# A change to a kernel

A Trainium2 kernel in raw Bass. Each change is traced through the code before it is run; then its result is given, and at the end why.

## The inputs

From the reference program:

~~~python
kernel_name = 'mk_gnn_preln_d4_gnn_r32_7e4ca6'
~~~

The reference program's inputs, by name, type and shape:

~~~text
x: float32 [3125, 256]
src: int32 [53125]
dst: int32 [53125]
edge_type_8: int32 [53125]
edge_weight: float32 [53125]
L0_gnn_w_self: float32 [256, 256]
L0_gnn_w_neigh: float32 [256, 256]
L1_gnn_W1: float32 [256, 128]
L1_gnn_b1: float32 [128]
L1_gnn_W2: float32 [128, 256]
L1_gnn_b2: float32 [256]
L2_gnn_W: float32 [256, 256]
L2_gnn_b: float32 [256]
L3_gnn_W0: float32 [8, 256, 256]
L3_gnn_b0: float32 [256]
L3_gnn_W1: float32 [8, 256, 256]
L3_gnn_b1: float32 [256]
~~~

## The kernel

This version passes the check below. Parts that the changes do not touch are left out, as marked.

~~~python
from contextlib import ExitStack
import numpy as np
import concourse.bass as bass
from concourse import mybir
F32 = mybir.dt.float32
BF16 = mybir.dt.bfloat16
I32 = mybir.dt.int32
U32 = mybir.dt.uint32
ALU = mybir.AluOpType
ACT = mybir.ActivationFunctionType
AXX = mybir.AxisListType.X
P = 128
# ... lines 13 to 15 left out
PAD_DST = 4095.0
class Steps:
    def __init__(self, eng, sem, per, t):
        self.eng, self.sem, self.per, self.t, self.k = eng, sem, per, t, 0
# ... lines 20 to 25 left out
def build_gnn(nc, x, src, dst, edge_type, edge_weight, w_self, w_neigh, gcn_w1, gcn_b1, gcn_w2,
              gcn_b2, hop_w, hop_b, rel_w0, rel_b0, rel_w1, rel_b1, out):
    N, D = x.shape
    E = src.shape[0]
    HID = gcn_w1.shape[1]
    REL = rel_w0.shape[0]
    TILES = -(-N // P)
    LAST = N - (TILES - 1) * P
    NPAD = TILES * P
    CHUNKS = -(-E // P)
    QUAD = 4
    QUADS = CHUNKS // QUAD
    VISITS = QUADS + TILES - 1
    KB = D // P
    BUCKETS = TILES + 1
    QP, QB = 104, 4
    F = QB * P
    GRING = 32
# ... lines 44 to 47 left out
    BOUNDS = P - 1
    TSHIFT = 7
    assert QP * QB == CHUNKS and CHUNKS % GRING == 0 and GRING == 2 * STAGE
    assert D == 256 and HID == P and E < CHUNKS * P and 1 << TSHIFT == P
    LOADED = [(lo, min(lo + 8, TILES - 1)) for lo in range(0, TILES - 1, 8)] + [(TILES - 1, TILES)]
    NORMED = LOADED[:-2] + [(LOADED[-2][0], TILES)]
    TAIL = E - (CHUNKS - 1) * P
    BCK = TILES + 1
    SLOTS = P * TILES * BCK
    HALF = 13
# ... lines 58 to 63 stand in the diff
    def groups_until(h):
        return (h // 2) * PER_TILE + (h % 2) * len(GROUPS[0])
# ... lines 66 to 71 left out
    with ExitStack() as ctx:
        def sb(name, shape, dt=F32):
            return ctx.enter_context(nc.sbuf_tensor(name, shape, dt))
        def psum(name, shape):
            return ctx.enter_context(nc.psum_tensor(name, shape, F32))
        def sem(name):
            return ctx.enter_context(nc.semaphore(name))
# ... lines 79 to 81 left out
        sorted_dram = dram("edges_sorted", (CHUNKS * P, 4))
# ... lines 83 to 87 left out
        t_sb = sb("t_sb", [P, TILES * D])
        gathered = sb("gathered", [P, GRING * D])
        stream = sb("stream", [P, 2, TILES * P])
        onehot = sb("onehot", [P, 2 * QUAD, P])
        iota = sb("iota", [P, P])
        tilebase = sb("tilebase", [P, BUCKETS])
        edges = sb("edges", [P, CHUNKS, 4])
        recs = sb("recs", [P, RECS, BCK, 4])
        local = sb("local", [P, 2, 2, BCK])
        pos_u = sb("pos_u", [P, CHUNKS], U32)
# ... lines 98 to 104 stand in the diff
        hdinv = sb("hdinv", [P, TILES])
        ident = sb("ident", [P, P])
        lower = sb("lower", [P, P])
        ones = sb("ones", [P, P])
        eps = sb("eps", [P, 1])
        wself_t = sb("wself_t", [P, KB, D])
        wneigh_t = sb("wneigh_t", [P, KB, D])
        hopw_t = sb("hopw_t", [P, KB, D])
# ... lines 113 to 130 left out
        drops = sb("drops", [P, 8])
        flag = sb("flag", [P, 1], I32)
# ... lines 133 to 163 stand in the diff
        c_block = t_sb[:, LANE:2 * LANE]
# ... lines 165 to 174 left out
        tot, base, totals = (scratch(32)[:, 0:BUCKETS] for _ in range(3))
        ends = [scratch(32 + BUCKETS) for _ in range(2)]
        agg = [psum("agg0", [P, 512]), psum("agg1", [P, 512])]
        turn_ps = psum("turn_ps", [P, 2 * KB, P])
# ... lines 179 to 187 stand in the diff
        s_x = sem("x_loaded")
        s_edge = sem("edges_loaded")
        s_w = sem("weights_loaded")
        s_wrel = [sem("rel_w0_loaded"), sem("rel_w1_loaded")]
        s_fill = sem("memory_filled")
# ... lines 193 to 211 stand in the diff
        s_scat = [sem(f"quad_of_rows_moved{k}") for k in range(GQ)]
# ... lines 213 to 219 left out
        s_wt = sem("weight_turned")
        s_wtc = sem("weight_turned_copied")
# ... lines 222 to 227 left out
        s_drops = sem("drops_counted")
        s_dropmm = sem("drops_summed")
        s_flag = sem("flag_ready")
        s_sorted = sem("records_sorted")
        s_scat_stage = sem("scatter_stage_filled")
        s_bounds = sem("bounds_ready")
        s_srt = sem("sorted_reloaded")
# ... lines 235 to 244 left out
        c_stored = [sem(f"count_half_stored{j}") for j in range(2)]
# ... lines 246 to 279 left out
        sage = product + norm + second + ("square_ready", "length_ready", "degree_ready", "degree_root",
                                          "product2_ready", "product2_free")
# ... lines 282 to 359 left out
        def relation_rows(n, t):
            last = TILES - (4 if n == "hop2" else 2)
# ... lines 362 to 374 left out
        def _(sp):
            def load_x(done):
                for k, (lo, hi) in enumerate(LOADED[:-1]):
                    sp.dma_start(x_sb[:, lo * D:hi * D].rearrange("p (t d) -> p t d", d=D),
# ... lines 379 to 390 stand in the diff
            sp.dma_start(w1_sb[:], gcn_w1.rearrange("(k p) o -> p k o", p=P)).then_inc(s_w, 16)
# ... lines 392 to 396 left out
            sp.wait_ge(s_bounds, 1)
            for i in range(TILES + 1):
                if i < TILES:
                    last = sp.value_load(bounds[BOUNDS:P, i + 1:i + 2], min_val=0, max_val=QUADS - 1)
                    sp.wait_ge(scat_landed, last + 1)
# ... lines 402 to 406 left out
                if i >= 1:
                    t = i - 1
                    for part in range(2):
                        for at in range(groups_until(2 * t + part + 1))[-2:]:
                            who, done = evicted_by(at)
                            sp.wait_ge(evicted[who], done)
                        sp.dma_start(dense(w_dram, t, part), half(t, part)).then_inc(w_stored[t % 2][part], 16)
                        lo, hi = PARTS[part]
                        sp.dma_start(dense(c_dram, t, part), c_block[:, lo * P:hi * P]).then_inc(c_stored[part], 16)
# ... lines 416 to 421 left out
            sp.wait_ge(s_flag, 1)
            with sp.If(irregular(sp) > 0):
                for part in range(2):
                    sp.wait_ge(c_stored[part], 16 * TILES)
                    for k in range(2):
                        sp.wait_ge(w_stored[k][part], 16 * ((TILES + 1 - k) // 2))
                sp.wait_ge(g_clear, 1)
# ... lines 429 to 438 stand in the diff
                        if t >= 1:
# ... lines 440 to 442 left out
            for k, n in enumerate(DENSE):
                of = c_dram if n in ("gcn1", "gcn2") else w_dram
                for t in range(TILES):
                    at = TILES * (k + 1) + t
                    for part in range(2):
                        if n == "gcn1":
                            sp.wait_ge(c_stored[part], 16 * (t + 1))
# ... lines 450 to 452 left out
                        sp.dma_start(half(at, part), dense(of, t, part)).then_inc(s_stream[at % 2][part], 16)
                if n == "gcn1":
                    load_relations(rel_w0, rel_b0, s_wrel[0])
            for pi, n in enumerate(RELS):
# ... lines 457 to 460 left out
                for q in range(QUADS):
                    sp.wait_ge(s_scat[q % GQ], (q // GQ + (pi + 1) * ROUNDS + 1) * (16 * QUAD))
                    sp.sem_inc(quad_landed, 1)
# ... lines 464 to 499 stand in the diff
                    pool.indirect_dma_start(
                        recs_dram, bass.IndirectOffsetOnAxis(ap=pos_u[0:rows, c:c + 1], axis=0),
                        edges[0:rows, c, :], None).then_inc(s_scat[q % GQ], 16)
                if q >= 2:
                    pool.wait_ge(s_scat[(q - 2) % GQ], ((q - 2) // GQ + 1) * 16 * QUAD)
                    pool.sem_inc(scat_landed, 1)
            for q in range(QUADS - 2, QUADS):
                pool.wait_ge(s_scat[q % GQ], (q // GQ + 1) * 16 * QUAD)
                pool.sem_inc(scat_landed, 1)
            pool.wait_ge(s_flag, 1)
            with pool.If(irregular(pool) > 0):
                pool.wait_ge(s_sort_pos, 1)
                with pool.Fori(0, BLOCKS) as r:
                    nc.gpsimd.tensor_copy(stage_idx[:], sort_pos[:, bass.ds(r * STAGE, STAGE)]
                                          ).then_inc(s_scat_stage, 1)
                    nc.gpsimd.tensor_copy(stage_rec[:].rearrange("p (c f) -> p c f", f=4),
                                          edges[:, bass.ds(r * STAGE, STAGE), :]).then_inc(s_scat_stage, 1)
# ... lines 517 to 527 left out
            for pi, n in enumerate(RELS):
                for g in range(REL // 2):
                    pool.wait_ge(pair_stored[g], 16 * TILES * (pi + 1) + 1)
                for c in range(CHUNKS):
                    slot = c % GRING
                    if c % QUAD == 0:
                        pool.wait_ge(quad_free, pi * (QUADS - 1) + c // QUAD + 1)
                    pool.indirect_dma_start(
                        gathered[:, slot * D:(slot + 1) * D], None, tables[n],
                        bass.IndirectOffsetOnAxis(ap=idx_rel[:, c:c + 1], axis=0)
                    ).then_inc(s_scat[slot // QUAD], 16)
        @block.tensor
# ... lines 540 to 546 stand in the diff
                        pe.wait_ge(s_edgef, first + b - 1)
                    for f in range(4):
# ... lines 549 to 571 stand in the diff
                    pe.wait_ge(s_wtc, k)
                for m in range(KB):
                    for j in range(KB):
                        mm = pe.transpose(turn_ps[:, j * KB + m, :],
# ... lines 576 to 584 stand in the diff
                    mm = pe.transpose(turn_ps[:, k, :], r, ident[:])
                mm.then_inc(S[n, "rows_turned"], 1)
            def turn_normed(n, t, b):
# ... lines 588 to 592 left out
                for k in range(KB):
                    mm = pe.transpose(normed_ps[n][:, k, :], normed[:, b, k * P:(k + 1) * P], ident[:])
                mm.then_inc(S[n, "normed_turned"], 1)
            def product(to, rows_t, blocks, done):
                for k, w in enumerate(blocks):
                    mm = pe.matmul(to, rows_t[:, k, :], w, start=(k == 0), stop=(k == len(blocks) - 1))
                mm.then_inc(done, 1)
# ... lines 600 to 619 left out
            pe.sem_inc(S["sage", "product2_free"], 1)
            pe.sem_inc(S["sage", "product_free"], 1)
            pe.sem_inc(S["sage", "rows_turned"], 1)
            pe.sem_inc(S["sage", "normed_turned"], 2)
# ... lines 624 to 660 left out
            for i in range(2 * (TILES - 1) + 9):
# ... lines 662 to 670 left out
                if i % 2:
# ... lines 672 to 675 left out
                    if 0 <= (i - 7) // 2 < TILES:
                        turn_normed("sage", (i - 7) // 2, ((i - 7) // 2) % 2)
                else:
                    if 0 <= (i - 8) // 2 < TILES:
# ... lines 680 to 685 stand in the diff
                pe.sem_inc(g_acc_free, 1)
# ... lines 687 to 695 stand in the diff
                        pe.wait_ge(g_ready, 1)
                        pe.sem_clear(g_ready)
                        pe.matmul(agg[0][:, 0:2 * P], src_hot[:, 0, 0, :],
                                  pair_hot[:, 0, 0, :, :].rearrange("p k d -> p (k d)"),
                                  start=first and k == 0, stop=True, skip_group_check=True)
                        pe.matmul(agg[1][:, 0:1], pair_hot[:, 0, 0, 1, :], ones[:, 0:1], start=first and k == 0,
                                  stop=True, skip_group_check=True).then_inc(g_free, 1)
# ... lines 703 to 766 left out
            def visits_of(n):
# ... lines 768 to 770 left out
                def group(q, t, b, half_, first=False):
                    u = q + t
                    pe.wait_ge(quad_landed, q + (quads0 + 1))
                    for k in range(QUAD):
# ... lines 775 to 781 left out
                        elif k == 0 and not first:
                            mm.then_inc(quad_free, 1)
# ... lines 784 to 792 left out
            for n in RELS:
# ... lines 794 to 796 left out
                    pe.sem_inc(S[n, "rows_turned"], 1)
# ... lines 798 to 825 stand in the diff
                               turn_ps[:].rearrange("p k o -> p (k o)")).then_inc(s_wtc, 1)
            for k, (lo, hi) in enumerate(NORMED):
                act.wait_ge(s_mv, hi)
                nc.scalar.activation(rstd_all[:, lo:hi], mv_all[:, lo:hi, 1], ACT.Sqrt, bias=eps[:]).then_inc(s_std, 1)
                act.wait_ge(s_rstd, 2 * (k + 1))
                for t in range(lo, hi):
                    nc.scalar.activation(ht(t), xt(t), ACT.Relu, scale=rstd_all[:, t:t + 1],
                                         bias=shift_all[:, t:t + 1]).then_inc(s_scaled, 1)
            for g in range(REL // 2):
                act.sem_inc(pair_stored[g], 1)
            def copy_turned(n, blocks, t):
                act.wait_ge(S[n, "rows_turned"], count(n, t) + 2)
                nc.scalar.copy(turned[:, 0:blocks, :].rearrange("p k o -> p (k o)"),
                               turn_ps[:, 0:blocks, :].rearrange("p k o -> p (k o)")
                               ).then_inc(S[n, "turned_copied"], 1)
            def copy_normed(n, t):
                act.wait_ge(S[n, "normed_turned"], count(n, t) + 3)
                nc.scalar.copy(normed_t[:], normed_ps[n][:, 0:KB, :]).then_inc(S[n, "normed_copied"], 1)
# ... lines 844 to 977 left out
        def _(dve):
            prep = Steps(dve, s_prep, 0, 0)
            def stats(k):
                lo, hi = NORMED[k]
                for t in range(lo, hi):
                    nc.vector.bn_stats(bn_all[:, t, :], xt(t)).then_inc(s_bn, 1)
                dve.wait_ge(s_bn, hi)
                for t in range(lo, hi):
                    nc.vector.bn_aggr(mv_all[:, t, :], bn_all[:, t, :]).then_inc(s_mv, 1)
            def scales(k):
                lo, hi = NORMED[k]
                dve.wait_ge(s_std, k + 1)
                nc.vector.reciprocal(rstd_all[:, lo:hi], rstd_all[:, lo:hi]).then_inc(s_rstd, 1)
# ... lines 991 to 1086 stand in the diff
                nc.vector.bn_aggr(small[:, 0, 0:2], bnst[:]).then_inc(S[n, "var_ready"], 1)
            def norm_rows(n, step, t, rows, to):
# ... lines 1089 to 1100 left out
            def relations(n, t):
                rows, shared = relation_rows(n, t)
                for g in range(REL // 2):
# ... lines 1104 to 1106 left out
                    nc.vector.tensor_tensor(rows[:, 2 * g:2 * g + 2, :], y_ps[g][:], relb_sb[:], ALU.add
                                            ).then_inc(S[n, "y_added"], 1)
            def sage_degrees(n, t):
# ... lines 1110 to 1115 stand in the diff
                dve.sem_inc(S[n, "degree_ready"], 1)
            def sage_update(n, t):
# ... lines 1118 to 1166 left out
            def evict(h, group):
# ... lines 1168 to 1170 left out
                if group < 2:
# ... lines 1172 to 1174 left out
                    if t >= 1:
                        dve.wait_ge(c_stored[part], 16 * t)
# ... lines 1177 to 1183 left out
            for i in range(2 * (TILES - 1) + 9):
# ... lines 1185 to 1187 left out
                if i % 2 == 0:
                    if 0 <= (i - 4) // 2 < TILES:
                        sage_degrees("sage", (i - 4) // 2)
                    if 0 <= (i - 6) // 2 < TILES:
# ... lines 1192 to 1197 stand in the diff
                    if ahead and group == 1:
                        onehots(i + 1, "dst")
# ... lines 1200 to 1211 left out
            def bucket_ends(sums_):
# ... lines 1213 to 1215 left out
                for j in range(5):
# ... lines 1217 to 1224 stand in the diff
                dve.wait_ge(s_totmm, 1)
                end = bucket_ends(prod[:, 0:BUCKETS])
                prep(nc.vector.tensor_copy(totals, prod[:, 0:BUCKETS]))
# ... lines 1228 to 1232 left out
                with dve.Fori(0, BUCKETS) as t:
# ... lines 1234 to 1239 left out
                    step(nc.vector.scalar_tensor_tensor(mask, scan[1][:, 256:], base[:, bass.ds(t, 1)], mask,
                                                        ALU.add, ALU.mult))
                    step(nc.vector.tensor_tensor(pos, pos, mask, ALU.add))
                    step.close()
# ... lines 1244 to 1250 stand in the diff
                            edge = edges[:, bass.ds(q * QUAD + k, 1), :].rearrange("p c f -> p (c f)")
# ... lines 1252 to 1255 left out
                            nc.vector.tensor_scalar(pair_hot[:, 0, 0, 1, :], iota[:], tilebase[:, bass.ds(t, 1)],
                                                    edge[:, 1:2], ALU.add, ALU.is_equal).then_inc(g_cnt, 1)
                            dve.wait_ge(g_cnt, 1)
                            dve.sem_clear(g_cnt)
                            nc.vector.tensor_scalar(pair_hot[:, 0, 0, 0, :], pair_hot[:, 0, 0, 1, :], edge[:, 2:3],
                                                    None, ALU.mult).then_inc(g_ready, 1)
# ... lines 1262 to 1403 left out
~~~

## The check

Each version is built for the chip and then run in the instruction-level simulator with its race detector on. The run must end, and the outputs must be finite and agree with the reference within bounds. A version can fail by a data race, a semaphore race, a deadlock, NaN or inf, wrong values, a read of memory that it has not written, or a refusal by the build. The simulator fills memory that was never written with NaN and refuses most reads of bytes that still belong to an earlier tile.

## Change 1, to the kernel above

~~~diff
--- before.py
+++ after.py
@@ -58,6 +58,9 @@
     PARTS = ((0, HALF), (HALF, TILES))
     HALVES = 2 * TILES
     RECS = 3
+    GR = 16
+    RANKED = CHUNKS // GR
+    COLS = GR * TILES
     BANKS = 3
     GROUPS = [[list(range(a, min(a + 2, hi))) for a in range(lo, hi, 2)] for lo, hi in PARTS]
     PER_TILE = sum(len(g) for g in GROUPS)
@@ -98,7 +101,9 @@
         idx_rel = sb("idx_rel", [P, CHUNKS], U32)
         stage_idx = sb("stage_idx", [P, STAGE], U32)
         stage_rec = sb("stage_rec", [P, STAGE * 4])
-        tails = sb("tails", [P, QB, TILES])
+        carry = sb("carry", [P, 2, TILES])
+        lower_b = sb("lower_b", [P, P], BF16)
+        ones_b = sb("ones_b", [P, P], BF16)
         bounds = sb("bounds", [P, TILES + 1], I32)
         degc = sb("degc", [P, TILES])
         dinv = sb("dinv", [P, TILES, 2])
@@ -133,31 +138,26 @@
         post2n = sb("post2n", [P, D])
         flat_i = gathered[0:QP, 0:3 * F].bitcast(I32)
         flat_w = gathered[0:QP, 3 * F:4 * F]
-        flat_next = gathered[0:QP, 4 * F:5 * F].bitcast(I32)
-        flat_f = gathered[0:QP, 5 * F:9 * F]
-        flat_s = gathered[0:QP, 9 * F:13 * F]
-        place = gathered[0:QP, 9 * F:10 * F]
-        stays = gathered[0:QP, 10 * F:11 * F]
-        rank, carried, beyond, over = (gathered[0:QP, 11 * F + k * P:11 * F + (k + 1) * P] for k in range(4))
-        spill, limit = (gathered[0:QP, 12 * F + k * P:12 * F + (k + 1) * P] for k in range(2))
-        drop = gathered[0:QP, 13 * F:14 * F]
-        tile_of = gathered[0:QP, 13 * F:14 * F].bitcast(I32)
-        src_tile = gathered[0:QP, 14 * F:15 * F]
-        dst_tile = gathered[0:QP, 15 * F:16 * F]
+        flat_f = gathered[0:QP, 4 * F:7 * F]
+        tile_of = gathered[0:QP, 7 * F:9 * F].bitcast(I32)
+        flat_tile = gathered[0:QP, 9 * F:11 * F]
+        row_next = gathered[0:QP, 11 * F:11 * F + 2].bitcast(I32)
+        ended = gathered[0:QP, 11 * F + 32:11 * F + 32 + TILES]
+        drop = gathered[0:QP, 12 * F:13 * F]
+        flat_s = gathered[0:QP, 4 * F:8 * F]
         LANE = TILES * P
-        hits = t_sb[0:QP, 0:LANE]
-        runs = t_sb[0:QP, LANE:2 * LANE]
-        reset = stream[0:QP, 0, :]
-        picked = stream[0:QP, 1, :]
+        hot_src = t_sb[:, 0:CHUNKS * TILES // 2].bitcast(BF16).rearrange("p (c s) -> p c s", s=TILES)
+        picked = stream[:, 0, 0:2 * COLS].rearrange("p (k n) -> p k n", k=2)
+        number = stream[:, 1, 0:2 * GR]
+        number_i = stream[:, 1, 32:32 + 2 * GR].bitcast(I32)
+        number_l = stream[:, 1, 64:64 + 2 * GR].bitcast(I32)
+        spill = stream[:, 1, 96:96 + 2 * GR]
+        lies = stream[:, 1, 128:128 + 2 * GR]
         relw_flat = relw[:].rearrange("p k r d -> p (k r d)")
         empty = relw_flat[:, 0:TILES * BCK * 4]
         G0 = TILES * BCK * 4
-        goes_on = [relw_flat[0:QP, G0 + a:G0 + a + (QB - b) * QP]
-                   for b, a in enumerate((0, 4 * QP, 7 * QP, 9 * QP))]
-        first_diag = [relw_flat[0:QP, G0 + (10 + b) * QP:G0 + (11 + b) * QP] for b in range(QB)]
+        src_tile, first_slot, spills = (relw_flat[:, G0 + k * CHUNKS:G0 + (k + 1) * CHUNKS] for k in range(3))
         wraw = y_sb[:].rearrange("p r d -> p (r d)")
-        near_within = t_sb[:, 0:TILES * QUADS // 2].bitcast(BF16).rearrange("p (t q) -> p t q", t=TILES)
-        groups = t_sb[:, 3 * F:3 * F + TILES]
         pair_hot = gathered[:, 0:2 * 14 * 2 * P].rearrange("p (s b k d) -> p s b k d", s=2, b=14, k=2)
         src_hot = relw_flat[:, 0:2 * 14 * P].rearrange("p (s b d) -> p s b d", s=2, b=14)
         hot_sum = relw_flat[:, 2 * 14 * P:2 * 14 * P + 4 * P].rearrange("p (k d) -> p k d", k=4)
@@ -179,9 +179,10 @@
         prod = psum("prod", [P, 512])
         y_ps = [psum(f"y{g}", [P, 2, D]) for g in range(REL // 2)]
         prod2 = y_ps[0][:, 1, 0:HID]
-        row_ps = prod[0:QP, 0:QB * QP]
-        pos_ps = y_ps[2][:].rearrange("p a b -> p (a b)")
-        carry_ps = y_ps[3][:].rearrange("p a b -> p (a b)")[0:QP, 0:QB * TILES]
+        tiles_ps = [agg[k][:, 0:QB * QP] for k in range(2)]
+        rank_ps = [y_ps[2 + k][:].rearrange("p a b -> p (a b)") for k in range(2)]
+        ends_ps = prod[:, 0:TILES]
+        drops_ps = y_ps[1][:, 0, 0:1]
         built_ps = y_ps[1:]
         normed_ps = {"sage": y_ps[0][:].rearrange("p a (b c) -> p (a b) c", c=P), "hop2": turn_ps}
         normed_ps["sage2"] = normed_ps["sage"]
@@ -193,19 +194,20 @@
         s_pad = sem("padding_ready")
         s_const = sem("constants_made")
         s_prep = sem("prep_dve_steps")
+        s_src = sem("sources_loaded")
+        s_dst = sem("destinations_loaded")
+        s_next = sem("next_rows_loaded")
+        s_tile = sem("flat_tiles_ready")
+        s_tile_t = sem("flat_tiles_turned")
         s_flat = sem("flat_fields_ready")
         s_flat_t = sem("flat_fields_turned")
         s_edgef = sem("edge_fields_copied")
-        s_stays = sem("run_marks_ready")
-        s_reset = sem("run_marks_spread")
-        s_reset_free = sem("run_marks_used")
-        s_diag = sem("first_tiles_on_diagonal")
-        s_rows = sem("first_tiles_in_rows")
-        s_goes = sem("runs_compared")
-        s_tails = sem("run_tails_counted")
-        s_carry = sem("run_carries_summed")
-        s_place = sem("places_ready")
-        s_place_t = sem("places_turned")
+        s_ended = sem("row_ends_compared")
+        s_endmm = sem("row_ends_counted")
+        s_hot = sem("source_tile_onehots_ready")
+        s_ranked = sem("groups_numbered")
+        s_carry = sem("counts_carried")
+        s_picked = sem("numbers_picked")
         s_pos = sem("positions_ready")
         s_prefill = sem("buckets_emptied")
         s_empty = sem("empty_records_made")
@@ -379,12 +381,23 @@
                                  x[lo * P:hi * P].rearrange("(t p) d -> p t d", p=P)).then_inc(done, 16)
             def load_last(done):
                 sp.dma_start(x_sb[0:LAST, (TILES - 1) * D:TILES * D], x[(TILES - 1) * P:N]).then_inc(done, 16)
-            load_x(s_x)
+            def load_edges(a, to, done):
+                sp.dma_start(to[0:QP - 1, :], a[0:(QP - 1) * F].rearrange("(q e) -> q e", e=F)).then_inc(done, 16)
+                sp.dma_start(to[QP - 1:QP, 0:E - (QP - 1) * F],
+                             a[(QP - 1) * F:E].rearrange("(q e) -> q e", q=1)).then_inc(done, 16)
             sp.wait_ge(s_pad, 1)
-            load_last(s_x)
+            load_edges(src, flat_i[:, 0:F], s_src)
+            load_edges(dst, flat_i[:, F:2 * F], s_dst)
+            load_edges(edge_type, flat_i[:, 2 * F:3 * F], s_edge)
+            load_edges(edge_weight, flat_w, s_edge)
+            sp.dma_start(row_next[0:QP - 2], dst[0:(QP - 1) * F].rearrange("(q e) -> q e", e=F)[1:QP - 1, 0:2]
+                         ).then_inc(s_next, 16)
+            sp.dma_start(row_next[QP - 2:QP - 1], dst[(QP - 1) * F:(QP - 1) * F + 2].rearrange("(q e) -> q e", q=1)
+                         ).then_inc(s_next, 16)
             sp.wait_ge(s_empty, 1)
             sp.dma_start(recs_dram.rearrange("(p c) f -> p (c f)", p=P), empty).then_inc(s_prefill, 16)
-            sp.wait_ge(s_edge, 16 * 15)
+            load_x(s_x)
+            load_last(s_x)
             for k, w in enumerate((w_self, w_neigh, hop_w)):
                 sp.dma_start(wraw[:, k * KB * D:(k + 1) * KB * D].rearrange("p (m i) -> p m i", m=KB),
                              w.rearrange("(m p) i -> p m i", p=P)).then_inc(s_w, 16)
@@ -429,10 +442,7 @@
                 load_x(g_x)
                 load_last(g_x)
                 sp.wait_ge(s_sorted, 16 * CHUNKS)
-                for b in range(QB):
-                    sp.dma_start(flat_s[:, b * 4 * P:(b + 1) * 4 * P],
-                                 sorted_dram[b * QP * P:(b + 1) * QP * P].rearrange("(q e) f -> q (e f)", q=QP)
-                                 ).then_inc(s_srt, 16)
+                sp.dma_start(flat_s, sorted_dram.rearrange("(q e) f -> q (e f)", q=QP)).then_inc(s_srt, 16)
                 sp.wait_ge(g_stored, 16 * 2 * TILES * TILES)
                 for t in range(TILES):
                     for part in range(2):
@@ -464,36 +474,39 @@
             sp.wait_ge(s_out, 16 * TILES)
         @block.gpsimd
         def _(pool):
-            nc.gpsimd.memset(flat_i[:, 0:QB * P], 0).then_inc(s_fill, 1)
-            nc.gpsimd.memset(flat_i[:, QB * P:2 * QB * P], int(PAD_DST)).then_inc(s_fill, 1)
-            nc.gpsimd.memset(flat_i[:, 2 * QB * P:3 * QB * P], 0).then_inc(s_fill, 1)
-            nc.gpsimd.memset(flat_w, 0.0).then_inc(s_fill, 1)
-            nc.gpsimd.memset(flat_next, int(PAD_DST)).then_inc(s_fill, 1)
+            for k, value in enumerate((0, int(PAD_DST), 0)):
+                nc.gpsimd.memset(flat_i[:, (k + 1) * F - P:(k + 1) * F], value).then_inc(s_fill, 1)
+            nc.gpsimd.memset(flat_w[:, F - P:F], 0.0).then_inc(s_fill, 1)
+            nc.gpsimd.memset(row_next, int(PAD_DST)).then_inc(s_fill, 1)
             nc.gpsimd.memset(x_sb[:, (TILES - 1) * D:TILES * D], 0.0).then_inc(s_fill, 1)
             pool.wait_ge(s_fill, 6)
             pool.sem_inc(s_pad, 1)
+            nc.gpsimd.memset(empty, -1.0).then_inc(s_empty, 1)
             nc.gpsimd.iota(iota[:], pattern=[[1, P]], base=0, channel_multiplier=0,
                            allow_small_or_imprecise_dtypes=True).then_inc(s_const, 1)
             nc.gpsimd.iota(tilebase[:], pattern=[[P, BUCKETS]], base=0, channel_multiplier=0,
                            allow_small_or_imprecise_dtypes=True).then_inc(s_const, 1)
             nc.gpsimd.memset(ident[:], 0.0).then_inc(s_fill, 1)
             nc.gpsimd.memset(lower[:], 0.0).then_inc(s_fill, 1)
-            pool.wait_ge(s_fill, 8)
+            nc.gpsimd.memset(lower_b[:], 0.0).then_inc(s_fill, 1)
+            pool.wait_ge(s_fill, 9)
             nc.gpsimd.affine_select(out=ident[:], in_=ident[:], compare_op=ALU.not_equal, fill=1.0,
                                     base=0, pattern=[[-1, P]], channel_multiplier=1).then_inc(s_const, 1)
-            nc.gpsimd.affine_select(out=lower[:], in_=lower[:], compare_op=ALU.is_ge, fill=1.0,
-                                    base=0, pattern=[[-1, P]], channel_multiplier=1).then_inc(s_const, 1)
+            for to in (lower, lower_b):
+                nc.gpsimd.affine_select(out=to[:], in_=to[:], compare_op=ALU.is_ge, fill=1.0,
+                                        base=0, pattern=[[-1, P]], channel_multiplier=1).then_inc(s_const, 1)
             nc.gpsimd.memset(ones[:], 1.0).then_inc(s_const, 1)
             nc.gpsimd.memset(eps[:], LN_EPS).then_inc(s_const, 1)
-            nc.gpsimd.memset(empty, -1.0).then_inc(s_empty, 1)
+            nc.gpsimd.memset(ones_b[:], 1.0).then_inc(s_const, 1)
             nc.gpsimd.memset(h_sb[:, :, D:D + 1], 1.0).then_inc(s_const, 1)
             pool.wait_ge(s_prefill, 16)
             for q in range(QUADS):
                 for k in range(QUAD):
                     c = q * QUAD + k
-                    if c % QP == 0:
-                        pool.wait_ge(s_edgef, c // QP + 1)
-                        pool.wait_ge(s_pos, c // QP + 1)
+                    if c == 0:
+                        pool.wait_ge(s_edgef, QB)
+                    if c % (2 * GR) == 0:
+                        pool.wait_ge(s_pos, c // (2 * GR) + 1)
                     if k == 0 and q >= GQ:
                         pool.wait_ge(s_scat[q % GQ], (q // GQ) * 16 * QUAD)
                     rows = P if c < CHUNKS - 1 else TAIL
@@ -540,7 +553,13 @@
         def _(pe):
             pe.sem_inc(pair_free, 4)
             pe.sem_inc(sum_free, 2)
-            pe.wait_ge(s_const, 7)
+            pe.wait_ge(s_const, 9)
+            for k in range(2):
+                pe.wait_ge(s_tile, k + 1)
+                for b in range(QB):
+                    mm = pe.transpose(tiles_ps[k][:, b * QP:(b + 1) * QP],
+                                      flat_tile[:, k * F + b * P:k * F + (b + 1) * P], ident[0:QP, 0:QP])
+                mm.then_inc(s_tile_t, 1)
             def turn_edges(rows, first):
                 for b in range(QB):
                     if first + b >= 2:
@@ -549,23 +568,29 @@
                         mm = pe.transpose(y_ps[b % 2][0:P, f // 2, (f % 2) * P:(f % 2) * P + QP],
                                           rows(b, f), ident[0:QP, 0:QP])
                     mm.then_inc(s_flat_t, 1)
+            def count_ends(done):
+                pe.wait_ge(s_ended, done)
+                pe.matmul(ends_ps, ones[0:QP, :], ended, start=True, stop=True).then_inc(s_endmm, 1)
             pe.wait_ge(s_flat, 1)
-            turn_edges(lambda b, f: flat_f[:, (f * QB + b) * P:(f * QB + b + 1) * P], 0)
-            pe.wait_ge(s_diag, QB)
-            for b in range(QB):
-                mm = pe.matmul(row_ps[:, b * QP:(b + 1) * QP], ones[0:QP, 0:QP], first_diag[b], start=True, stop=True)
-            mm.then_inc(s_rows, 1)
-            for b in range(QB):
-                pe.wait_ge(s_goes, QB)
-                pe.wait_ge(s_tails, b + 1)
-                for a in range(b + 1):
-                    mm = pe.matmul(carry_ps[:, b * TILES:(b + 1) * TILES],
-                                   goes_on[a][:, (b - a) * QP:(b - a + 1) * QP], tails[0:QP, a, :],
-                                   start=a == 0, stop=a == b)
-                mm.then_inc(s_carry, 1)
-                pe.wait_ge(s_place, b + 1)
-                pe.transpose(pos_ps[:, b * QP:(b + 1) * QP], place[:, b * P:(b + 1) * P], ident[0:QP, 0:QP]
-                             ).then_inc(s_place_t, 1)
+            pe.wait_ge(s_edge, 16 * 4)
+            turn_edges(lambda b, f: (flat_w if f == 2 else flat_f[:, (0, F, 0, 2 * F)[f]:(0, F, 0, 2 * F)[f] + F]
+                                     )[:, b * P:(b + 1) * P], 0)
+            count_ends(1)
+            for g in range(RANKED):
+                pe.wait_ge(s_hot, g // 2 + 1)
+                if g >= 2:
+                    pe.wait_ge(s_picked, g - 1)
+                hot = hot_src[:, g * GR:(g + 1) * GR, :].rearrange("p c s -> p (c s)")
+                pe.matmul(rank_ps[g % 2][:, 0:COLS], lower_b[:], hot, start=True, stop=True, skip_group_check=True)
+                for j in range(1, GR + 1):
+                    mm = pe.matmul(rank_ps[g % 2][:, j * TILES:COLS + TILES], ones_b[:],
+                                   hot[:, 0:COLS + TILES - j * TILES], start=False, stop=True, skip_group_check=True)
+                if g >= 1:
+                    pe.wait_ge(s_carry, g)
+                    mm = pe.matmul(rank_ps[g % 2][:, 0:COLS + TILES].rearrange("p (c s) -> p c s", s=TILES), ident[:],
+                                   carry[:, (g - 1) % 2, :].unsqueeze(1).broadcast_to([P, GR + 1, TILES]),
+                                   start=False, stop=True, skip_group_check=True)
+                mm.then_inc(s_ranked, 1)
             pe.wait_ge(s_w, 16 * 8)
             for k in range(3):
                 if k >= 1:
@@ -576,9 +601,6 @@
                                           wraw[:, (k * KB + m) * D + j * P:(k * KB + m) * D + (j + 1) * P], ident[:])
                 mm.then_inc(s_wt, 1)
             pe.wait_ge(s_wtc, 3)
-            pe.wait_ge(s_drops, 1)
-            pe.matmul(agg[0][:, 0:1], ones[0:QP, :], drops[0:QP, 7:8], start=True, stop=True).then_inc(s_dropmm, 1)
-            pe.wait_ge(s_flag, 1)
             def turn(n, rows, t):
                 pe.wait_ge(S[n, "rows_ready"], count(n, t) + 1)
                 for k, r in enumerate(rows):
@@ -680,6 +702,9 @@
                         sage_table("sage", (i - 8) // 2)
                     if 0 <= (i - 4) // 2 < TILES:
                         rows_product("sage", (i - 4) // 2, columns(wneigh_t, wself_t))
+            pe.wait_ge(s_drops, 1)
+            pe.matmul(drops_ps, ones[:], drops[:, 1:2], start=True, stop=True).then_inc(s_dropmm, 1)
+            pe.wait_ge(s_flag, 1)
             with pe.If(irregular(pe) > 0):
                 pe.sem_inc(g_sum_free, 2)
                 pe.sem_inc(g_free, 1)
@@ -687,9 +712,9 @@
                 pe.wait_ge(s_tot, 1)
                 pe.matmul(prod[:, 0:BUCKETS], ones[:], tot, start=True, stop=True)
                 pe.matmul(prod[:, 64:64 + BUCKETS], lower[:], tot, start=True, stop=True).then_inc(s_totmm, 1)
-                pe.wait_ge(s_srt, 16 * QB)
-                turn_edges(lambda b, f: flat_s[:, b * 4 * P:(b + 1) * 4 * P].rearrange("q (e f) -> q f e", f=4)[:, f, :],
-                           QB)
+                pe.wait_ge(s_srt, 16)
+                turn_edges(lambda b, f: flat_s.rearrange("q (e f) -> q f e", f=4)[:, f, b * P:(b + 1) * P], QB)
+                count_ends(2)
                 pe.wait_ge(s_bounds, 2)
                 def general_group(q, half_, first=False):
                     for k in range(QUAD):
@@ -798,28 +823,8 @@
                 over_tiles(pe, visits_of(n), parts[n])
         @block.scalar
         def _(act):
-            act.wait_ge(s_pad, 1)
-            full = (CHUNKS - QP) * P
-            for a, to, off in ((dst, flat_i[:, F:2 * F], 0), (dst, flat_next, 1), (src, flat_i[:, 0:F], 0),
-                               (edge_type, flat_i[:, 2 * F:3 * F], 0), (edge_weight, flat_w, 0)):
-                act.dma_start(to[:, 0:F - P].rearrange("q (b e) -> q b e", e=P),
-                              a[off:off + full].rearrange("(b q e) -> q b e", q=QP, e=P)).then_inc(s_edge, 16)
-                act.dma_start(to[0:QP - 1, F - P:F],
-                              a[off + full:off + full + (QP - 1) * P].rearrange("(q e) -> q e", e=P)
-                              ).then_inc(s_edge, 16)
-                act.dma_start(to[QP - 1:QP, F - P:F - P + TAIL - off],
-                              a[off + full + (QP - 1) * P:E].rearrange("(q e) -> q e", q=1)).then_inc(s_edge, 16)
-            act.wait_ge(s_const, 7)
+            act.wait_ge(s_const, 9)
             nc.scalar.activation(small[:, 0, 20:21], eps[:], ACT.Sqrt).then_inc(s_warm, 1)
-            def spread(b):
-                act.wait_ge(s_stays, 1)
-                if b:
-                    act.wait_ge(s_reset_free, b)
-                nc.scalar.copy(reset.rearrange("q (s e) -> q s e", e=P),
-                               stays[:, b * P:(b + 1) * P].unsqueeze(1).broadcast_to([QP, TILES, P])
-                               ).then_inc(s_reset, 1)
-            for b in range(QB):
-                spread(b)
             for k, w in enumerate((wself_t, wneigh_t, hopw_t)):
                 act.wait_ge(s_wt, k + 1)
                 nc.scalar.copy(w[:].rearrange("p k o -> p (k o)"),
@@ -991,96 +996,88 @@
                 dve.wait_ge(s_rstd, 2 * k + 1)
                 nc.vector.scalar_tensor_tensor(shift_all[:, lo:hi], mv_all[:, lo:hi, 0], -1.0, rstd_all[:, lo:hi],
                                                ALU.mult, ALU.mult).then_inc(s_rstd, 1)
-            dve.wait_ge(s_edge, 16 * 15)
-            for f, k in ((0, 0), (1, 1), (3, 2)):
-                prep(nc.vector.tensor_copy(flat_f[:, f * F:(f + 1) * F], flat_i[:, k * F:(k + 1) * F]))
-            nc.vector.tensor_copy(flat_f[:, 2 * F:3 * F], flat_w).then_inc(s_flat, 1)
-            dve.wait_ge(s_const, 7)
+            def tiles_of(k, done):
+                tiles = tile_of[:, k * F:(k + 1) * F]
+                dve.wait_ge(done, 16 * 2)
+                prep(nc.vector.tensor_scalar(tiles, flat_i[:, k * F:(k + 1) * F], TSHIFT, None, ALU.logical_shift_right))
+                nc.vector.tensor_copy(flat_tile[:, k * F:(k + 1) * F], tiles).then_inc(s_tile, 1)
+            def onehots_of_tiles(k):
+                chunks = slice(2 * k * GR, 2 * (k + 1) * GR)
+                nc.vector.tensor_tensor(hot_src[:, chunks, :],
+                                        src_tile[:, chunks].unsqueeze(2).broadcast_to([P, 2 * GR, TILES]),
+                                        iota[:, 0:TILES].unsqueeze(1).broadcast_to([P, 2 * GR, TILES]), ALU.is_equal
+                                        ).then_inc(s_hot, 1)
+            def by_chunk(of):
+                return of.rearrange("p (b q) -> p b q", b=QB)
+            tiles_of(0, s_src)
+            tiles_of(1, s_dst)
+            dve.wait_ge(s_const, 9)
+            dve.wait_ge(s_tile_t, 1)
+            prep(nc.vector.tensor_copy(src_tile.rearrange("p (q b) -> p b q", b=QB), by_chunk(tiles_ps[0])))
+            onehots_of_tiles(0)
+            dve.wait_ge(s_edge, 16 * 4)
+            prep(nc.vector.tensor_copy(flat_f[:, 0:2 * F], flat_i[:, 0:2 * F]))
+            nc.vector.tensor_copy(flat_f[:, 2 * F:3 * F], flat_i[:, 2 * F:3 * F]).then_inc(s_flat, 1)
+            turned_dst = by_chunk(tiles_ps[1])
+            dve.wait_ge(s_tile_t, 2)
+            src_b, first_b, spills_b = (of.rearrange("p (q b) -> p b q", b=QB) for of in (src_tile, first_slot, spills))
+            prep(nc.vector.scalar_tensor_tensor(first_b, turned_dst, float(BCK), src_b, ALU.mult, ALU.add))
+            prep(nc.vector.tensor_tensor(spills_b, turned_dst, src_b, ALU.is_equal))
+            prep(nc.vector.scalar_tensor_tensor(spills, src_tile, -float(TILES), spills, ALU.add, ALU.mult))
+            prep(nc.vector.tensor_scalar(spills, spills, float(P * TILES * BCK), None, ALU.add))
             def copy_edges(first):
                 for b in range(QB):
                     dve.wait_ge(s_flat_t, first + b + 1)
                     nc.vector.tensor_copy(
-                        edges[:, b * QP:(b + 1) * QP, :],
+                        edges[:].rearrange("p (q b) f -> p b q f", b=QB)[:, b, :, :],
                         y_ps[b % 2][:].rearrange("p a (g e) -> p e (a g)", g=2)[:, 0:QP, :]
                     ).then_inc(s_edgef, 1)
                 dve.wait_ge(s_edgef, first + QB)
-            prep(nc.vector.tensor_tensor(drop, flat_i[:, F:2 * F], flat_next, ALU.is_gt))
-            prep(nc.vector.tensor_reduce(drops[0:QP, 0:1], drop, AXX, ALU.add))
-            for to, k in ((dst_tile, 1), (src_tile, 0)):
-                prep(nc.vector.tensor_scalar(tile_of, flat_i[:, k * F:(k + 1) * F], TSHIFT, None, ALU.logical_shift_right))
-                prep(nc.vector.tensor_copy(to, tile_of))
-            by_chunk = dst_tile.rearrange("q (b e) -> q b e", e=P)
-            stays_b = stays.rearrange("q (b e) -> q b e", e=P)
-            prep(nc.vector.memset(stays_b[:, :, 0:1], 0.0))
-            prep(nc.vector.tensor_tensor(stays_b[:, :, 1:P], by_chunk[:, :, 1:P], by_chunk[:, :, 0:P - 1], ALU.is_equal))
-            dve.sem_inc(s_stays, 1)
-            for b in range(QB):
-                nc.vector.tensor_scalar(first_diag[b], ident[0:QP, 0:QP], dst_tile[:, b * P:b * P + 1], None, ALU.mult
-                                        ).then_inc(s_diag, 1)
+            def count_ends(last, done):
+                nc.vector.scalar_tensor_tensor(ended, tilebase[0:QP, 0:TILES], float(P - 1),
+                                               last.broadcast_to([QP, TILES]), ALU.add, ALU.is_ge).then_inc(s_ended, 1)
+                dve.wait_ge(s_endmm, done)
+                prep(nc.vector.memset(bounds[:, 0:1], 0))
+                prep(nc.vector.tensor_copy(bounds[:, 1:], ends_ps))
+                dve.sem_inc(s_bounds, 1)
             copy_edges(0)
-            dve.wait_ge(s_rows, 1)
-            for b in range(QB):
-                prep(nc.vector.tensor_scalar(goes_on[b], row_ps[:, b * QP:QB * QP],
-                                             dst_tile[:, b * P + P - 1:b * P + P], None, ALU.is_equal))
-                nc.vector.tensor_tensor(goes_on[b][:, 0:QP], goes_on[b][:, 0:QP], lower[0:QP, 0:QP], ALU.mult
-                                        ).then_inc(s_goes, 1)
-            def bounds_and_indices():
+            count_ends(flat_f[:, 2 * F - 1:2 * F], 1)
+            for k in range(RANKED // 2):
+                if k + 1 < RANKED // 2:
+                    onehots_of_tiles(k + 1)
+                chunks = slice(2 * k * GR, 2 * (k + 1) * GR)
+                for j in range(2):
+                    g = 2 * k + j
+                    dve.wait_ge(s_ranked, g + 1)
+                    nc.vector.tensor_copy(carry[:, g % 2, :], rank_ps[j][:, COLS:COLS + TILES]).then_inc(s_carry, 1)
+                    nc.vector.tensor_tensor(picked[:, j, :], rank_ps[j][:, 0:COLS],
+                                            hot_src[:, g * GR:(g + 1) * GR, :].rearrange("p c s -> p (c s)"), ALU.mult
+                                            ).then_inc(s_picked, 1)
+                dve.wait_ge(s_picked, 2 * k + 2)
+                prep(nc.vector.tensor_reduce(number, picked.rearrange("p k (c s) -> p (k c) s", s=TILES), AXX, ALU.add))
+                prep(nc.vector.tensor_copy(number_i, number))
+                prep(nc.vector.tensor_scalar(number_l, number_i, 2 * P - 1, None, ALU.bitwise_and))
+                prep(nc.vector.tensor_copy(number, number_l))
+                prep(nc.vector.scalar_tensor_tensor(spill, number, float(P), spills[:, chunks], ALU.is_ge, ALU.mult))
+                prep(nc.vector.scalar_tensor_tensor(lies, number, float(TILES * BCK), first_slot[:, chunks],
+                                                    ALU.mult, ALU.add))
+                prep(nc.vector.tensor_tensor(lies, lies, spill, ALU.subtract))
+                nc.vector.tensor_copy(pos_u[:, chunks], lies).then_inc(s_pos, 1)
+                if k == 4:
+                    dve.wait_ge(s_x, 16 * len(LOADED))
+                if 4 <= k < 4 + len(NORMED):
+                    stats(k - 4)
+                    scales(k - 4)
+            dve.wait_ge(s_pos, RANKED // 2)
+            def index_relations():
                 nc.vector.scalar_tensor_tensor(idx_rel[:], edges[:, :, 3], float(NPAD), edges[:, :, 0],
                                                ALU.mult, ALU.add).then_inc(s_idx, 1)
-                near = slice(BOUNDS - 31, P)
-                group_ends = edges[:].rearrange("p (q k) f -> p q k f", k=QUAD)[near, :, QUAD - 1, 1]
-                prep(nc.vector.scalar_tensor_tensor(near_within[near],
-                                                    tilebase[near, 0:TILES].unsqueeze(2).broadcast_to([32, TILES, QUADS]),
-                                                    float(P - 1),
-                                                    group_ends.unsqueeze(1).broadcast_to([32, TILES, QUADS]),
-                                                    ALU.add, ALU.is_ge))
-                prep(nc.vector.tensor_reduce(groups[near], near_within[near], AXX, ALU.add))
-                prep(nc.vector.memset(bounds[near], 0))
-                prep(nc.vector.tensor_copy(bounds[near, 1:], groups[near]))
-                dve.sem_inc(s_bounds, 1)
-            bounds_and_indices()
-            hits3 = hits.rearrange("q (s e) -> q s e", e=P)
-            runs3 = runs.rearrange("q (s e) -> q s e", e=P)
-            picked3 = picked.rearrange("q (s e) -> q s e", e=P)
-            for b in range(QB):
-                st, dt = src_tile[:, b * P:(b + 1) * P], dst_tile[:, b * P:(b + 1) * P]
-                prep(nc.vector.tensor_tensor(hits3, st.unsqueeze(1).broadcast_to([QP, TILES, P]),
-                                             iota[0:QP, 0:TILES].unsqueeze(2).broadcast_to([QP, TILES, P]), ALU.is_equal))
-                dve.wait_ge(s_reset, b + 1)
-                prep(nc.vector.tensor_tensor_scan(runs, reset, hits, 0.0, ALU.mult, ALU.add))
-                dve.sem_inc(s_reset_free, 1)
-                nc.vector.tensor_copy(tails[0:QP, b, :], runs3[:, :, P - 1]).then_inc(s_tails, 1)
-                prep(nc.vector.tensor_tensor(picked, hits, runs, ALU.mult))
-                prep(nc.vector.tensor_reduce(rank, picked3.rearrange("q s e -> q e s"), AXX, ALU.add))
-                dve.wait_ge(s_carry, b + 1)
-                prep(nc.vector.tensor_tensor(picked3, hits3,
-                                             carry_ps[:, b * TILES:(b + 1) * TILES].unsqueeze(2).broadcast_to([QP, TILES, P]),
-                                             ALU.mult))
-                prep(nc.vector.tensor_reduce(carried, picked3.rearrange("q s e -> q e s"), AXX, ALU.add))
-                prep(nc.vector.scalar_tensor_tensor(carried, dt, dt[:, 0:1], carried, ALU.is_equal, ALU.mult))
-                prep(nc.vector.scalar_tensor_tensor(rank, rank, -1.0, carried, ALU.add, ALU.add))
-                prep(nc.vector.tensor_tensor(limit, st, dt, ALU.is_equal))
-                prep(nc.vector.tensor_scalar(limit, limit, float(P), float(P), ALU.mult, ALU.add))
-                prep(nc.vector.tensor_tensor(over, rank, limit, ALU.is_ge))
-                prep(nc.vector.tensor_reduce(drops[0:QP, b + 1:b + 2], over, AXX, ALU.add))
-                prep(nc.vector.tensor_scalar(beyond, rank, float(P), None, ALU.is_ge))
-                prep(nc.vector.tensor_scalar(spill, st, -1.0, float(TILES), ALU.mult, ALU.add))
-                prep(nc.vector.tensor_tensor(spill, spill, beyond, ALU.mult))
-                prep(nc.vector.tensor_tensor(spill, spill, st, ALU.add))
-                prep(nc.vector.scalar_tensor_tensor(spill, dt, float(BCK), spill, ALU.mult, ALU.add))
-                prep(nc.vector.scalar_tensor_tensor(rank, beyond, -float(P), rank, ALU.mult, ALU.add))
-                prep(nc.vector.scalar_tensor_tensor(spill, rank, float(TILES * BCK), spill, ALU.mult, ALU.add))
-                nc.vector.tensor_scalar(place[:, b * P:(b + 1) * P], spill, float(SLOTS - 1), None, ALU.min
-                                        ).then_inc(s_place, 1)
-                dve.wait_ge(s_place_t, b + 1)
-                nc.vector.tensor_copy(pos_u[:, b * QP:(b + 1) * QP], pos_ps[:, b * QP:(b + 1) * QP]).then_inc(s_pos, 1)
-            nc.vector.tensor_reduce(drops[0:QP, 7:8], drops[0:QP, 0:QB + 1], AXX, ALU.add).then_inc(s_drops, 1)
-            dve.wait_ge(s_dropmm, 1)
-            nc.vector.tensor_copy(flag[:], agg[0][:, 0:1]).then_inc(s_flag, 1)
-            dve.wait_ge(s_x, 16 * len(LOADED))
-            for k in range(len(NORMED)):
-                stats(k)
-                scales(k)
+            index_relations()
+            prep(nc.vector.memset(drops[:], 0.0))
+            prep(nc.vector.tensor_tensor(drop[:, 0:F - 1], flat_f[:, F:2 * F - 1], flat_f[:, F + 1:2 * F], ALU.is_gt))
+            dve.wait_ge(s_next, 16 * 2)
+            prep(nc.vector.tensor_tensor(drop[:, F - 1:F], flat_i[:, 2 * F - 1:2 * F], row_next[:, 0:1], ALU.is_gt))
+            prep(nc.vector.tensor_reduce(drops[0:QP, 0:1], drop, AXX, ALU.add))
             dve.wait_ge(s_wtc, 3)
             def norm_stats(n, step, rows):
                 step(nc.vector.bn_stats(bnst[:], rows))
@@ -1110,6 +1107,8 @@
                 b = t % 2
                 dve.wait_ge(S[n, "rows_ready"], count(n, t) + 1)
                 counted = post[:, D + 1:D + 2] if n == "sage" else degc[:, t:t + 1]
+                if n == "sage":
+                    prep(nc.vector.tensor_copy(degc[:, t:t + 1], counted))
                 prep(nc.vector.tensor_scalar(small[:, b, 6:7], counted, 1.0, None, ALU.add))
                 prep(nc.vector.tensor_scalar(small[:, b, 7:8], post[:, D:D + 1], 1.0, None, ALU.add))
                 prep(nc.vector.tensor_scalar(small[:, b, 8:10], small[:, b, 6:8], DEG_EPS, None, ALU.max))
@@ -1192,6 +1191,9 @@
                         sage_update("sage", (i - 6) // 2)
                 elif 0 <= (i - 7) // 2 < TILES:
                     sage_normed("sage", (i - 7) // 2)
+                if i == 2 * TILES + 3:
+                    prep(nc.vector.tensor_reduce(drops[:, 2:3], degc[:], AXX, ALU.add))
+                    nc.vector.tensor_tensor(drops[:, 1:2], drops[:, 0:1], drops[:, 2:3], ALU.subtract).then_inc(s_drops, 1)
                 for group in range(len(GROUPS[i % 2])) if i < HALVES else ():
                     if evicted_by(groups_until(i) + group)[0] == 1:
                         evict(i, group)
@@ -1217,8 +1219,13 @@
                     a, b = ends[j % 2], ends[(j + 1) % 2]
                     prep(nc.vector.tensor_tensor(b[:, 32:], a[:, 32:], a[:, 32 - (1 << j):-(1 << j)], ALU.add))
                 return ends[1][:, 32:]
+            dve.wait_ge(s_dropmm, 1)
+            nc.vector.tensor_scalar(flag[:], drops_ps, float(E), None, ALU.add).then_inc(s_flag, 1)
+            dve.wait_ge(s_flag, 1)
             with dve.If(irregular(dve) > 0):
                 dve.wait_ge(S["sage", "table_ready"], TILES)
+                for part in range(2):
+                    dve.wait_ge(c_stored[part], 16 * TILES)
                 nc.vector.memset(xt(TILES - 1), 0.0).then_inc(g_clear, 1)
                 bucket_totals()
                 dve.sem_inc(s_tot, 1)
@@ -1244,7 +1251,8 @@
                 prep(nc.vector.tensor_copy(sort_pos, pos))
                 dve.sem_inc(s_sort_pos, 1)
                 copy_edges(QB)
-                bounds_and_indices()
+                count_ends(flat_s[:, 4 * F - 3:4 * F - 2], 2)
+                index_relations()
                 def general_onehots(t, s):
                     def group(q, half_, first=False):
                         for k in range(QUAD):
~~~

### Trace

1. Hunks in order.
 - Constants: GR=16, RANKED=416/16=26, COLS=16*TILES.
 - Buffers: `tails` goes; `carry`, `lower_b`, `ones_b` come.
 - Views on `gathered`, `t_sb`, `stream` and `relw` are redrawn. PSUM views: `tiles_ps` on agg0/agg1, `rank_ps` on y2/y3, `ends_ps` on prod, `drops_ps` on y1.
 - Semaphores: run-mark names go; s_src, s_dst, s_next, s_tile, s_hot, s_ranked, s_carry, s_picked and others come.
 - SP: edge loads move here from ACT; x loads come after the prefill; the `s_edge` wait before the weights goes.
 - General path: one reload of `flat_s`.
 - Pool: memsets, constants (s_const 9), `s_pos` per 32 chunks.
 - PE: tile transposes, `count_ends`, 26 ranked groups, drops matmul moved after the sage loop.
 - ACT: edge loads and `spread` go.
 - DVE: new numbering loop with `stats`/`scales` inside it; drops and flag moved late; `degc` copied in `sage_degrees`.

2. Pool counts. Before `pool.wait_ge(s_fill, 6)` stand three flat_i memsets, flat_w, row_next and x_sb: 6. Then ident, lower and lower_b make 9. s_const: iota, tilebase, ident, two selects less one already counted is corrected by listing: iota, tilebase, ident, lower, lower_b, ones, eps, ones_b, h_sb = 9, which the three `wait_ge(s_const, 9)` lines want.

3. SP loads. Each `load_edges` issues two DMAs: s_src 32, s_dst 32, s_edge 64, s_next 32, matching the waits 16*2, 16*2, 16*4, 16*2. The assert E<416*128 and 416 chunks give E of at least 53121, so row 103 receives 384+TAIL words, and the memset of columns F-P:F covers the rest. row_next: rows 0..101 from dst rows 1..102, row 102 from row 103's start, row 103 left at 4095. Every byte read has a writer ordered through s_pad.

4. Chunk layout. Row q, block b now holds edges q*512+b*128+lane, so c=4q+b. `edges[:].rearrange("p (q b) f -> p b q f")[:, b]` places them at that c. Field 2 comes from flat_w, field 3 from flat_f at 2F. Consistent with idx_rel and with the scatter of `edges[0:rows, c, :]`.

5. Bounds. `ended[q,t]` is 1 when the last dst of row q is at most 128t+127; the ones matmul sums over 104 rows. QUAD=4 chunks equal one row, so the counts per quad stay right. PE's prod is not reused before DVE has copied, because the next groups need `s_hot` 2, which comes after those prep steps.

6. Numbering arithmetic. The first matmul with start=True clears the bank's bits; the Trainium skill's PSUM page says a matmul without the flag overwrites where the bit is clear and adds where set. So columns COLS..COLS+TILES are overwritten at j=1 and added to for j=2..16, giving the carry total. Does a running count per source tile that never restarts at a destination tile give colliding slots? Number modulo 256 is kept; consecutive numbers in one bucket differ, off-diagonal ones at 128 or above fold back by P*TILES*BCK, and diagonal ones move to bucket TILES. Up to 128 (256 on the diagonal) per bucket stay distinct, so this closes.

7. Buffer reuse. At group g PE waits `s_picked` g-1, so pick g-2 has finished with rank_ps[g%2]; the carry copy g-2 was awaited at group g-1 by `s_carry` g-1. carry[g%2] is rewritten only after `s_ranked` g+3, past PE's read in group g+1. Sound.

8. Now the waits inside the DVE loop. At its end stand `if k == 4: dve.wait_ge(s_x, 16 * len(LOADED))` and `if 4 <= k < 4 + len(NORMED): stats(k - 4); scales(k - 4)`. `scales(0)` opens with `dve.wait_ge(s_std, 1)`. Who increments s_std? The ACT line `nc.scalar.activation(rstd_all..., ACT.Sqrt, bias=eps[:]).then_inc(s_std, 1)`.

9. What precedes that line on ACT? After s_const 9 and the warm activation comes `for k, w in enumerate((wself_t, wneigh_t, hopw_t)): act.wait_ge(s_wt, k + 1)` with a copy incrementing s_wtc; only then the NORMED loop. So ACT reaches s_std only after s_wt is 3. Formerly the scales ran on DVE after all ranking, when PE had already turned the weights.

10. Who increments s_wt? PE, at `mm.then_inc(s_wt, 1)` after the `for g in range(RANKED)` loop and `pe.wait_ge(s_w, 16 * 8)`. PE is one instruction stream, so all 26 groups must come first.

11. Run with numbers. DVE k=0..3 finish groups 0..7. At k=4 DVE issues onehots 5 (s_hot 6), handles groups 8 and 9 (s_carry 10, s_picked 10), posts s_pos 5, passes s_x, runs bn_stats and bn_aggr (s_mv 8 for the first entry), then waits s_std 1.
 PE: group 10 needs s_hot 6, s_picked 9, s_carry 10; all met, s_ranked 11. Group 11 needs s_hot 6, s_picked 10, s_carry 11. s_carry stays at 10, because the copy for group 10 belongs to DVE k=5.
 ACT: waits s_wt 1; s_wt is 0 as PE is in group 11.

12. Can anything break the ring? Could `s_wt` have an earlier increment, or ACT an earlier Sqrt to s_std? The printed PE code from its start to the weight turn has none, and the ACT stream up to the NORMED loop is printed: its first activation increments s_warm. Could the loop skip k=4? RANKED//2=13 and NORMED is non-empty, so k=4 is reached. The ring DVE (s_std) → ACT (s_wt) → PE (s_carry 11) → DVE holds on every schedule.

13. Remaining places. The drops matmul overwrites y1 after the building loop; s_drops at i=2*TILES+3 follows the last sage_degrees at i=2*TILES+2, so all `degc` columns are written. The ordering against ACT evictions of y1 sits in left-out lines. The flag sums to drops-E+E=0 for a regular list. None of this is reached.

14. Weighing: the arithmetic and buffer reuse close, but the circular wait of step 11 needs no particular timing and comes before any output is stored. The forecast is a deadlock.

Verdict before the run: it deadlocks (chance of passing: 3 in 100).

### Result

The version deadlocked.

~~~text
DeadlockException: Deadlock detected!
simulate(): machine quiescent with 33 timeline(s) still parked — deadlock:
  core 0 I-107: parked on SemWait { wait: SyncWait { sync_type: semaphore, id: 167, ant_name: Some("blocks_evicted_by_dve"), wait_mode: sem_ge_imm, wait_value: Some(3), wait_reg: None }, receive_overhead_ns: 0 }
  core 0 I-15868: parked on SemWait { wait: SyncWait { sync_type: semaphore, id: 141, ant_name: Some("weight_turned"), wait_mode: sem_ge_imm, wait_value: Some(1), wait_reg: None }, receive_overhead_ns: 8 }
  core 0 I-19395: parked on SemWait { wait: SyncWait { sync_type: semaphore, id: 145, ant_name: Some("first_norm_roots"), wait_mode: sem_ge_imm, wait_value: Some(1), wait_reg: None }, receive_overhead_ns: 7 }
[cut]
~~~

## Trying a fix

Steps 8 to 12 found this ring: I-19395, first_norm_roots 1, is the DVE wait on s_std; I-15868, weight_turned 1, is the ACT wait on s_wt. I-107, blocks_evicted_by_dve 3, likely SP, only follows. The message is cut before PE's line.

~~~diff
--- before.py
+++ after.py
@@ -826,8 +826,4 @@
             act.wait_ge(s_const, 9)
             nc.scalar.activation(small[:, 0, 20:21], eps[:], ACT.Sqrt).then_inc(s_warm, 1)
-            for k, w in enumerate((wself_t, wneigh_t, hopw_t)):
-                act.wait_ge(s_wt, k + 1)
-                nc.scalar.copy(w[:].rearrange("p k o -> p (k o)"),
-                               turn_ps[:].rearrange("p k o -> p (k o)")).then_inc(s_wtc, 1)
             for k, (lo, hi) in enumerate(NORMED):
                 act.wait_ge(s_mv, hi)
@@ -837,4 +833,8 @@
                     nc.scalar.activation(ht(t), xt(t), ACT.Relu, scale=rstd_all[:, t:t + 1],
                                          bias=shift_all[:, t:t + 1]).then_inc(s_scaled, 1)
+            for k, w in enumerate((wself_t, wneigh_t, hopw_t)):
+                act.wait_ge(s_wt, k + 1)
+                nc.scalar.copy(w[:].rearrange("p k o -> p (k o)"),
+                               turn_ps[:].rearrange("p k o -> p (k o)")).then_inc(s_wtc, 1)
             for g in range(REL // 2):
                 act.sem_inc(pair_stored[g], 1)
~~~

With the roots first, ACT needs only s_mv and s_rstd, which DVE posts inside the numbering loop without PE. DVE then posts s_carry 11, PE finishes 26 groups and turns the weights, and ACT copies them before either wait for s_wtc 3. Counts and space stay equal. The earlier Relu writes, the late flag and the reuse of y1 for drops_ps are the remaining risks, because their other users partly stand in left-out lines. A pass is likely. Chance of passing: 80 in 100.

The patched version passed the check.

The pass bears out the ring: with the roots first, the run ends with every output right, though the patched version was not run on a chip. The patch cures the fault and keeps `stats` and `scales` inside the numbering loop. The new order on ACT gives up nothing: with `scales` in the loop, PE turns the first weight only after DVE has passed its wait for the first root at k=4, so no weight copy could come before that root. The words "without PE" in the try say too much: DVE needs PE's `s_ranked` in every trip of the loop, but PE waits there on no semaphore of ACT, and through DVE only for roots of earlier trips. That I-107 belongs to SP was a guess resting on left-out lines, marked as likely.

## Why change 1 failed

The code decides this case: each engine runs its own stream in order, so an engine that waits inside a loop gets no answer if the answering stream must first pass a wait that needs later trips of that loop, directly or, as with ACT here, through another engine.

In the kernel before the change, `scales` followed `dve.wait_ge(s_dropmm, 1)`, and PE issued that matmul after `pe.wait_ge(s_wtc, 3)`. A chip would hang too; the Trainium skill's page on debugging hangs names unsatisfiable semaphore waits as a cause.

The trace in hindsight. The forecast of a deadlock was right, and steps 8 to 11 decided it. The message confirms ACT's wait on `s_wt` and very likely DVE's on `s_std`, whose declared name stands in left-out lines; PE's wait on `s_carry` follows from the code alone, and the pass after only ACT's order was changed bears it out.

Step 5 gives one wrong reason: the next groups after `count_ends(1)`, 0 and 1, need only `s_hot` 1, and group 2 is the first to need 2. Its conclusion stands, because the groups write `rank_ps` in y2 and y3 and not `prod`.

Step 13 left the ordering of the drops matmul in y1 against ACT's evictions to left-out lines. The patched version keeps that matmul and passed, so the check raised no objection there. The numbering of step 6 and the buffer reuse of step 7 also stand unchanged in it.

To carry over. When a wait on another engine is moved earlier in a stream, into a loop for instance, list everything the answering engine must finish first in its own stream, and check that none of it needs, directly or through another engine, anything that the waiting engine does only after that wait.
